# A change to a kernel

A Trainium2 kernel in raw Bass. Each change is traced through the code before it is run; then its result is given, and at the end why.

## The inputs

From the reference program:

~~~python
kernel_name = 'mk_vit_tower_d1_tok_img768_r4_afa6cb'
~~~

The reference program's inputs, by name, type and shape:

~~~text
x: float32 [8, 3, 128, 128]
L0_tok_ln_gamma: float32 [3840]
L0_tok_ln_beta: float32 [3840]
L0_tok_w: float32 [3840, 192]
L0_tok_b: float32 [192]
L0_attn_qkv_w: float32 [576, 192]
L0_attn_qkv_b: float32 [576]
L0_attn_out_w: float32 [192, 192]
L0_attn_out_b: float32 [192]
L0_ffn_router_w: float32 [8, 192]
L0_ffn_w1: float32 [8, 192, 768]
L0_ffn_b1: float32 [8, 768]
L0_ffn_w2: float32 [8, 768, 192]
L0_ffn_b2: float32 [8, 192]
~~~

## The kernel

This version passes the check below. Parts that the changes do not touch are left out, as marked.

~~~python
from contextlib import ExitStack
import concourse.bass as bass
from concourse import mybir
F32 = mybir.dt.float32
F32R = mybir.dt.float32r
U32 = mybir.dt.uint32
ALU = mybir.AluOpType
ACT = mybir.ActivationFunctionType
AX_X = mybir.AxisListType.X
P = 128
PATCH = 16
LN_EPS = 1e-5
# ... lines 13 to 15 left out
def vit_tower(nc, x, tok_gamma, tok_beta, tok_w, tok_b, qkv_w, qkv_b, out_w, out_b,
              router_w, w1, b1, w2, b2, out):
    B, C, IMG, _ = x.shape
    D = tok_w.shape[1]
    E, _, F = w1.shape
    GRID = IMG // PATCH
    S = GRID * GRID
    T = B * S
    TT = T // P
    HD = D // HEADS
    NK = S // STRIDE
    SHIFTS = 5
    FEAT = SHIFTS * C * PATCH * PATCH
    QR = PATCH // 2
    REM = D - P
    FC = F // P
    SPAN = 3 * D + D + E
    OUT0, ROUT0 = 3 * D, 4 * D
    WROWS = 96
    HALO = 112
    NX = 8
    LMH = 2 * D + 2
    HIGH0 = D + 2
    STAGE = 2 * F + FC * D
    assert (D, HD, S, T, E, F) == (192, 16, 64, 512, 8, 768)
    with ExitStack() as ctx:
        def sb(name, shape, dt=F32):
            return ctx.enter_context(nc.sbuf_tensor(name, shape, dt))
        def sem(name):
            return ctx.enter_context(nc.semaphore(name))
        ps = ctx.enter_context(nc.psum_tensor("ps", [P, 8, 512], F32))
        BAND0 = 160
        band = sb("band", [P, 432])
        from_right = sb("from_right", [P, P])
        from_left = sb("from_left", [P, P])
# ... lines 51 to 56 stand in the diff
        group = sb("group", [P, 16])
        group8 = sb("group8", [P, 8])
        tri = sb("tri", [P, NK, 8])
        tri_p = sb("tri_p", [P, NK, 8])
# ... lines 61 to 66 left out
        iota_e = sb("iota_e", [P, E])
        early = sb("early", [P, C * QR * IMG + 2 * GRID * HALO])
        img = early[:, 0:C * QR * IMG].rearrange("p (c q w) -> p c q w", c=C, q=QR)
        halo_g = early[:, C * QR * IMG:].rearrange("p (k w r) -> p k w r", k=2, w=GRID)
        gb_nat = sb("gb_nat", [P, 2, 3, SHIFTS * C])
        gb = sb("gb", [P, 2, SHIFTS, 3 * C])
        gb_halo = sb("gb_halo", [P, 2, 2])
        shifted = sb("shifted", [P, SHIFTS * 2 * C * D])
        wsh = shifted[:, :].rearrange("p (s h n) -> p s h n", s=SHIFTS, h=2)
        merge = sb("merge", [P, (2 * C + 4) * D])
        w_sum = merge[:, 0:2 * C * D].rearrange("p (h c n) -> p h c n", h=2, c=C)
        w_halo = merge[:, 2 * C * D:(2 * C + 2) * D].rearrange("p (k n) -> p k n", k=2)
        wm_halo = merge[:, (2 * C + 2) * D:].rearrange("p (k n) -> p k n", k=2)
        big_r = sb("big_r", [P, 2 * NX * T], F32R)
        xh = big_r[:, 0:NX * T].rearrange("p (k t) -> p k t", k=NX)
        xl = big_r[:, NX * T:].rearrange("p (k t) -> p k t", k=NX)
        sq = sb("sq", [P, 3, 2, T])
        halo = sb("halo", [P, 4 * T])
        x_halo = halo[:, 0:2 * T].rearrange("p (k t) -> p k t", k=2)
        sq_halo = halo[:, 2 * T:].rearrange("p (k t) -> p k t", k=2)
        W1H, W1L, W1R, W2S = 0, F, 2 * F, 3 * F
        wsplit = [sb(f"wsplit{i}", [P, 3 * F + FC * 2 * D], F32R) for i in range(2)]
        wlmh = wsplit[1][:, 0:NX * LMH].rearrange("p (k n) -> p k n", k=NX)
        stage0 = sb("stage0", [P, STAGE])
        staged = [stage0[:, :], early[:, 0:STAGE]]
        mcol = sb("mcol", [P, 2, 2])
        u_part = sb("u_part", [P, D])
        u_sum = sb("u_sum", [P, D])
        bias_row = sb("bias_row", [P, D])
        tokb_row = sb("tokb_row", [1, D])
        qkvb_row = sb("qkvb_row", [P, 3 * D])
        outb_row = sb("outb_row", [P, D])
        st4 = sb("st4", [P, 6, TT])
        h_raw = sb("h", [P, TT * D])
        h = h_raw[:, :].rearrange("p (t d) -> p t d", t=TT)
# ... lines 102 to 107 stand in the diff
        wat = sb("wat", [P, 3, SPAN], F32R)
        b1raw = sb("b1raw", [E * FC, P])
        b1t = sb("b1t", [P, E * FC])
        b2sb = sb("b2sb", [E, D])
# ... lines 112 to 126 left out
        G, TG = 2, 2 * P
        prod = halo[:, 0:4 * D].rearrange("p (r s n) -> p r s n", r=2, s=2)
        part_sum = [a.rearrange("p (r t n) -> p r t n", r=2, t=2) for a in (halo[:, 4 * D:8 * D], raw[:, 8 * D:12 * D])]
        ptsb = halo[0:WROWS, 3 * T:4 * T]
# ... lines 131 to 136 stand in the diff
        pr = sb("pr", [P, TT, NS, HEADS])
        mx = sb("mx", [P, TT, HEADS])
        den = sb("den", [P, TT, HEADS])
        rden = sb("rden", [P, TT, HEADS])
# ... lines 141 to 149 left out
        lg = sb("lg", [P, TT, E])
# ... lines 151 to 156 left out
        gt = halo[0:E, 0:T].rearrange("e (t p) -> e t p", t=TT)
        lgt = halo[0:E, T:2 * T]
        d_gb, d_halo_w, d_tokb, d_rows, d_small, d_bqk, d_out = (
            sem(n) for n in ("d_gb", "d_halo_w", "d_tokb", "d_rows", "d_small", "d_bqk", "d_out"))
        d_img = [sem(f"d_img{c}") for c in range(C)]
        d_wsh = [[sem(f"d_wsh{half}_{s}") for s in range(SHIFTS)] for half in range(2)]
        d_stage = [sem("d_stage0"), sem("d_stage1")]
        s_prevps, s_prev = sem("s_prevps"), sem("s_prev")
        c_edge, c_pick, c_halo0, c_gath0, c_pool, c_band, c_shiftm, c_ones, c_mask, c_euler = (
            sem(n) for n in ("c_edge", "c_pick", "c_halo0", "c_gath0", "c_pool", "c_band", "c_shiftm", "c_ones",
                             "c_mask", "c_euler"))
        s_gbps, s_gb, s_m, s_gather = (sem(n) for n in ("s_gbps", "s_gb", "s_m", "s_gather"))
        s_tile = [sem(f"s_tile{c}") for c in range(C)]
        s_xt, s_xhi, s_xlo, s_xsq = (sem(n) for n in ("s_xt", "s_xhi", "s_xlo", "s_xsq"))
        s_ht, s_hcopy, s_hedge, s_hhi, s_hlo, s_hsq = (
            sem(n) for n in ("s_ht", "s_hcopy", "s_hedge", "s_hhi", "s_hlo", "s_hsq"))
# ... lines 173 to 178 stand in the diff
        s_nt, s_nhi, s_nlo = (sem(n) for n in ("s_nt", "s_nhi", "s_nlo"))
        s_qt, s_qtsb, s_kst, s_ktsb, s_kbd = (sem(n) for n in ("s_qt", "s_qtsb", "s_kst", "s_ktsb", "s_kbd"))
        s_vssb, s_vps, s_vbd = (sem(n) for n in ("s_vssb", "s_vps", "s_vbd"))
        s_tok, s_vtok, s_qk = (sem(n) for n in ("s_tok", "s_vtok", "s_qk"))
        s_prod, s_near, s_sps, s_sc, s_mx, s_sub, s_exp, s_rden = (
            sem(n) for n in ("s_prod", "s_near", "s_sps", "s_sc", "s_mx", "s_sub", "s_exp", "s_rden"))
        s_ptps, s_pt, s_pv, s_nvp, s_nv, s_pvn, s_ao, s_aodup = (
            sem(n) for n in ("s_ptps", "s_pt", "s_pv", "s_nvp", "s_nv", "s_pvn", "s_ao", "s_aodup"))
        s_vbias, s_row, s_at, s_ahi, s_alo, s_op, s_h2 = (
            sem(n) for n in ("s_vbias", "s_row", "s_at", "s_ahi", "s_alo", "s_op", "s_h2"))
        s_n2t, s_n2hi, s_n2lo = (sem(n) for n in ("s_n2t", "s_n2hi", "s_n2lo"))
        s_rl, s_rlsb, s_rt, s_gsub, s_gexp, s_gtop, s_gidx, s_gate = (
            sem(n) for n in ("s_rl", "s_rlsb", "s_rt", "s_gsub", "s_gexp", "s_gtop", "s_gidx", "s_gate"))
        s_gtps, s_gt, s_b2, s_b2add = (sem(n) for n in ("s_gtps", "s_gt", "s_b2", "s_b2add"))
        s_mm1, s_gelu, s_ghi, s_glo, s_mm2 = (sem(n) for n in ("s_mm1", "s_gelu", "s_ghi", "s_glo", "s_mm2"))
        s_w1hi, s_w2hi, s_w1m, s_w1lo, s_w2lo = (
            sem(n) for n in ("s_w1hi", "s_w2hi", "s_w1m", "s_w1lo", "s_w2lo"))
        s_evl, s_acc, s_dve = (sem(n) for n in ("s_evl", "s_acc", "s_dve"))
# ... lines 197 to 203 stand in the diff
        PTB, PVB, ATB, OB, N2B = (6, 2), (0, 1), (3, 4), (5, 6), (7, 4)
        RB = 5
        EARLY = 2
        LAG = 3
        HPB = [0, 1, 2, 3]
        GTB = HPB[(2 * FC - LAG - 1) % 4]
        AB = [4, 5, 6, 7]
        WGROUPS = [(0, 0, 4, 0), (1, 0, 4, 0), (0, 4, 4, 384), (1, 4, 4, 384)]
        XGROUPS = 2 * C
# ... lines 213 to 216 left out
        def loads_of(half, s):
            lo = half * P + OFF[s]
            return 16 * len(pieces(max(0, lo), min(2 * P, lo + P)))
        def gather_halo(k):
# ... lines 221 to 225 left out
                                  px[:, 1:GRID, :, :, 0]).then_inc(s_gather, 1)
            nc.vector.tensor_copy(halo_g[:, k, :, 64:HALO].rearrange("p w (c x) -> p w c x", c=C),
                                  px[:, :, :, q_edge, :]).then_inc(s_gather, 1)
        GATHERS = 3
# ... lines 230 to 235 stand in the diff
                                    ALU.subtract).then_inc(s_w1m, 1)
            pool.wait_ge(s_w1m, e + 1)
# ... lines 238 to 243 stand in the diff
            nc.gpsimd.tensor_tensor(w2v[:, :, 0:D], st[:, 2 * F:].rearrange("p (c n) -> p c n", c=FC),
                                    w2v[:, :, D:].bitcast(F32), ALU.subtract).then_inc(s_w2lo, 1)
        def copy(o, a):
            return nc.scalar.activation(o, a, ACT.Copy)
        def split_high(slot, part):
            st, ws = staged[slot], wsplit[slot]
            if part < 2:
                to = (W1H, W1R)[part]
                copy(ws[:, to:to + F], st[:, part * F:(part + 1) * F]).then_inc(s_w1hi, 1)
            else:
                c = slice((part - 2) * FC // 2, (part - 1) * FC // 2)
                copy(ws[:, W2S:].rearrange("p (c n) -> p c n", c=FC)[:, c, D:],
                     st[:, 2 * F:].rearrange("p (c n) -> p c n", c=FC)[:, c]).then_inc(s_w2hi, 1)
        def small_dmas(sp):
            def every(ap):
                return ap.unsqueeze(0).broadcast_to([P, ap.shape[0]])
            sp.dma_start(wraw[:, 0:6, 0:D], qkv_w.rearrange("(n p) d -> p n d", p=WROWS)).then_inc(d_small, 16)
            sp.dma_start(wraw[:, 6:8, 0:D], out_w.rearrange("(n p) d -> p n d", p=WROWS)).then_inc(d_small, 16)
            sp.dma_start(wraw[0:E, 8, 0:D], router_w).then_inc(d_small, 16)
            sp.dma_start(b1raw[:], b1.rearrange("e (c p) -> (e c) p", p=P)).then_inc(d_small, 16)
# ... lines 264 to 273 left out
        def triple(dst, x_of, w_of, x_stationary):
            order = ((0, 0), (0, 1), (1, 0), (2, 2), (3, 2)) if x_stationary else \
                ((0, 0), (1, 0), (0, 1), (2, 2), (3, 2))
            for n, (a, b) in enumerate(order):
                lhs, rhs = (x_of(a), w_of(b)) if x_stationary else (w_of(b), x_of(a))
                mm = nc.tensor.matmul(dst, lhs, rhs, start=(n == 0), stop=(n == 4))
            return mm
        HALO_W_DMAS = 3 * C
        def load_expert(sp, e, slot):
            st = staged[slot]
# ... lines 284 to 290 left out
        STAGE_DMAS = 4
        @block.sync
        def _(sp):
# ... lines 294 to 331 left out
        def _(pool):
# ... lines 333 to 357 left out
            nc.gpsimd.memset(ones_f[:], 1.0).then_inc(c_ones, 1)
            nc.gpsimd.memset(euler[:], 2.718281828459045).then_inc(c_euler, 1)
            nc.gpsimd.memset(neg_half[:], -0.5).then_inc(c_ones, 1)
# ... lines 361 to 379 left out
            then(nc.gpsimd.tensor_tensor(group8[:], group[:, 0:8], group[:, 8:16], ALU.add))
# ... lines 381 to 383 left out
            then(nc.gpsimd.tensor_tensor(tri_p[:], tri[:],
                                         group8[:, :].unsqueeze(1).broadcast_to([P, NK, 8]), ALU.mult))
            then(nc.gpsimd.memset(near[:], 0.0))
            then(nc.gpsimd.affine_select(out=near[:], in_=near[:], compare_op=ALU.not_equal, fill=NEG,
                                         base=0, pattern=[[-1, 2], [-8, 16]], channel_multiplier=1))
            then(nc.gpsimd.affine_select(out=near[:, 1], in_=near[:, 1], compare_op=ALU.not_equal, fill=NEG,
# ... lines 390 to 396 stand in the diff
                                        neg_half[:, 0:2], ALU.pow).then_inc(s_rs, 1)
            pool.wait_ge(c_ones, 3)
            for g in range(G):
                ts = slice(2 * g, 2 * g + 2)
                pool.wait_ge(s_stat, g + 1)
                nc.gpsimd.tensor_tensor(st4[:, 5, ts], st4[:, 4, ts], neg_half[:, ts], ALU.pow).then_inc(s_pow, 1)
# ... lines 403 to 408 stand in the diff
            nc.gpsimd.tensor_tensor(hb[:], h[:], const_row[:, :].unsqueeze(1).broadcast_to([P, TT, D]),
                                    ALU.add).then_inc(s_hb, 1)
            def near_values(g):
                ts = slice(2 * g, 2 * g + 2)
                pool.wait_ge(s_exp, g + 1)
                for s in range(2):
                    nc.gpsimd.tensor_tensor(part_sum[g][:, s].rearrange("p t (g d) -> p t g d", d=HD),
                                            kv[:, ts, s, D:].rearrange("p t (g d) -> p t g d", d=HD),
                                            pr[:, ts, NK + s].unsqueeze(3).broadcast_to([P, 2, HEADS, HD]),
                                            ALU.mult).then_inc(s_nvp, 1)
                pool.wait_ge(s_nvp, 2 * g + 2)
                nc.gpsimd.tensor_tensor(part_sum[g][:, 0], part_sum[g][:, 0], part_sum[g][:, 1],
                                        ALU.add).then_inc(s_nv, 1)
# ... lines 422 to 430 left out
            split_low(pool, 1, 1)
            with pool.Fori(1, E // 2) as i:
                for slot in range(2):
                    split_low(pool, i * 2 + slot, slot)
        @block.scalar
        def _(act):
            gv = tok_gamma.rearrange("(h p k) -> p h k", h=2, k=SHIFTS * C)
            bv = tok_beta.rearrange("(h p k) -> p h k", h=2, k=SHIFTS * C)
            act.dma_start(gb_nat[:, :, 0, :], gv).then_inc(d_gb, 16)
            act.dma_start(gb_nat[:, :, 1, :], bv).then_inc(d_gb, 16)
            act.wait_ge(d_img[1], 16)
            retile(copy, 1)
            for g in range(XGROUPS):
# ... lines 444 to 450 stand in the diff
                        dst = sq[:, c]
                    dst = dst.rearrange("p k (b y w) -> p k b y w", b=B, w=GRID)[:, :, :, :, 4 * wh:4 * wh + 4]
                    nc.scalar.activation(dst, src, ACT.Copy if out_t is xh else ACT.Square).then_inc(s_done, 1)
            for k in range(2):
                for wh in range(2):
                    act.wait_ge(s_ht, 2 * k + wh + 1)
                    src = ps[:, HB[2 * k + wh], :].rearrange("p (w y h b) -> p h b y w", w=4, b=B, h=2)
                    dst = x_halo[:, k].rearrange("p (b y w) -> p b y w", b=B, y=GRID)[:, :, :, 4 * wh:4 * wh + 4]
                    copy(dst[0:64], src[0:64, k]).then_inc(s_hcopy, 1)
                    to, of = ((1, 0), (0, 1))[k]
                    rows = GRID - 1
                    copy(dst[64:HALO, :, to:to + rows], src[64:HALO, 1 - k, :, of:of + rows]).then_inc(s_hcopy, 1)
            act.wait_ge(s_hcopy, 8)
            act.wait_ge(s_hedge, 2)
            copy(xh[0:HALO, 2 * C:NX], x_halo[0:HALO]).then_inc(s_hhi, 1)
            nc.scalar.activation(sq_halo[0:HALO], x_halo[0:HALO], ACT.Square).then_inc(s_hsq, 1)
# ... lines 467 to 492 stand in the diff
                     ps[:, banks[g], :].rearrange("p (k t) -> p k t", k=2)).then_inc(done, 1)
            def transposed_q(g):
                cols = slice(g * TG, (g + 1) * TG)
                act.wait_ge(s_qt, g + 1)
# ... lines 497 to 500 left out
            def token_major(t):
                act.wait_ge(s_tok, t + 1)
                copy(kv[:, t, 0, D:], ps[:, 3 * (t % 2) + 2, 0:D]).then_inc(s_vtok, 1)
            def previous(t):
                act.wait_ge(s_prevps, t + 1)
                copy(kv[:, t, 1], ps[:, PREVB[t % 2], 0:2 * D]).then_inc(s_prev, 1)
            def exponentials(g):
                act.wait_ge(s_sub, g + 1)
                nc.scalar.activation(pr[:, 2 * g:2 * g + 2], sc[:, 2 * g:2 * g + 2], ACT.Exp,
                                     scale=float(HD) ** -0.5).then_inc(s_exp, 1)
            def transposed_p(g):
                act.wait_ge(s_ptps, g + 1)
                copy(ptsb[:, g * TG:(g + 1) * TG], ps[0:WROWS, PTB[g], 0:TG]).then_inc(s_pt, 1)
            def last_columns_again(which, g, dst):
                for t in (2 * g, 2 * g + 1):
                    act.wait_ge(s_n, which * TT + t + 1)
                    copy(dst[:, t, D:], dst[:, t, P:D]).then_inc(s_ndup, 1)
# ... lines 518 to 528 left out
            copy(v_s[:], ps[0:S, KB, 2 * S:2 * S + D]).then_inc(s_vssb, 1)
# ... lines 530 to 549 left out
            def pair(i, last):
                for j in range(2 * FC):
                    k, f, slot = i * (2 * FC) + j, j % FC, j // FC
# ... lines 553 to 556 left out
                    copy(g_hi[:, j % NG], gf[:, j % NG]).then_inc(s_ghi, 1)
                    if last and slot == 1:
                        continue
                    if f == 1:
                        act.wait_ge(d_stage[1 - slot], (i + 1 + slot) * (16 * STAGE_DMAS))
# ... lines 562 to 567 left out
        def _(pe):
            pe.wait_ge(d_gb, 32)
            pe.wait_ge(c_ones, 1)
            pe.wait_ge(c_pool, 3)
# ... lines 572 to 574 left out
            dst = ps[:, 0, 0:2 * (SHIFTS - 1) * 9].rearrange("p (h s k) -> p s h k", h=2, s=SHIFTS - 1)
            for s, m in enumerate((from_right[:], from_left[:])):
                nc.tensor.matmul(dst[:, s].rearrange("p h (k c) -> p h k c", c=C), m,
                                 gb_nat[:, :, :, (s + 1) * C:(s + 2) * C], start=True, stop=True)
            for s, half, mats in ((2, 0, ((1, PATCH - P), (0, PATCH))), (2, 1, ((1, PATCH),)),
                                  (3, 0, ((0, -PATCH),)), (3, 1, ((0, P - PATCH), (1, -PATCH)))):
                for n, (of, by) in enumerate(mats):
                    mm = nc.tensor.matmul(dst[:, s, half], shift(by), gb_nat[:, of, :, (s + 1) * C:(s + 2) * C],
                                          start=(n == 0), stop=(n == len(mats) - 1))
            mm.then_inc(s_gbps, 1)
            for g in range(XGROUPS):
                c, wh = g // 2, g % 2
                pe.wait_ge(s_tile[c], 1)
                for w in range(4):
                    wx = 4 * wh + w
                    mm = nc.tensor.transpose(ps[:, XB[g], w * P:(w + 1) * P],
# ... lines 591 to 597 stand in the diff
                nc.tensor.matmul(dst, pick_left[:, left:left + HALO], gb_nat[:, :, 0:2, C + c],
                                 start=(c == 0), stop=False)
                nc.tensor.matmul(dst, pick_right[:, right:right + HALO], gb_nat[:, :, 0:2, 2 * C + c],
                                 start=False, stop=False)
            for c in range(C):
                above = BAND0 - 64 - PATCH * c
                nc.tensor.matmul(dst[:, 0:2], band[0:PATCH, above:above + HALO], gb_nat[0:PATCH, 0, 0:2, 3 * C + c],
                                 start=False, stop=False)
            for c in range(C):
                below = PICK0 - 64 - PATCH * c
                mm = nc.tensor.matmul(dst[:, 2:4], pick_last[:, below:below + HALO], gb_nat[:, 1, 0:2, 4 * C + c],
                                      start=False, stop=(c == C - 1))
            mm.then_inc(s_gbps, 1)
            pe.wait_ge(s_gather, 2 * GATHERS)
            for n in range(4):
                k, wh = n // 2, n % 2
                pe.wait_ge(s_xsq, n + 1)
                pe.wait_ge(s_xlo, n + 1)
                for w in range(4):
                    mm = nc.tensor.transpose(ps[0:HALO, HB[n], w * P:(w + 1) * P], halo_g[:, k, 4 * wh + w, :], ident)
                mm.then_inc(s_ht, 1)
            def rows(ch):
                return slice(0, P if ch < 2 * C else HALO)
            def embed(ch, t):
                tok = slice(t * P, (t + 1) * P)
                nc.tensor.matmul(ps[:, EMB0 + t, 0:LMH], xh[rows(ch), ch, tok], wlmh[rows(ch), ch, :],
                                 start=(ch == 0), stop=False)
                return nc.tensor.matmul(ps[:, EMB0 + t, D:LMH], xl[rows(ch), ch, tok], wlmh[rows(ch), ch, D:],
                                        start=False, stop=(ch == NX - 1))
# ... lines 627 to 656 stand in the diff
            for ch in range(C):
# ... lines 658 to 690 stand in the diff
            for ch in range(C, NX):
                mm = weight_sums(ch)
            mm.then_inc(s_emb, 1)
            for g in range(G):
                for t in (2 * g, 2 * g + 1):
# ... lines 696 to 701 stand in the diff
                        t = 2 * g + n
                        if r == 0:
                            pe.wait_ge(ready, count(t))
                        elif again:
                            pe.wait_ge(again, count(t))
                        mm = nc.tensor.transpose(ps[:, banks[g], r * TG + n * P:r * TG + (n + 1) * P],
                                                 src[:, t, r * P:(r + 1) * P], ident)
                mm.then_inc(done, 1)
            pe.wait_ge(s_watlo, 4)
# ... lines 711 to 713 left out
            for n, (col, part) in enumerate(((0, 0), (0, 1), (1, 2))):
                mm = nc.tensor.matmul(ps[:, UB, 0:D], bias_v[:, col:col + 1].broadcast_to([P, P]),
                                      wat[:, part, OUT0:OUT0 + D].bitcast(F32), start=(n == 0), stop=(n == 2))
            mm.then_inc(s_vbias, 1)
# ... lines 718 to 721 left out
            def transposed_q(g):
                cols = slice(g * TG, (g + 1) * TG)
                triple(ps[:, QB, 0:TG], nx(cols), wx_(slice(0, P)), False)
                triple(ps[:, QB, TG:2 * TG], nx(cols), wx_(slice(P, 2 * P)), False).then_inc(s_qt, 1)
            def token_major(t):
# ... lines 727 to 732 left out
                triple(ps[:, b0 + 2, 0:D], nx(own), wx_(slice(2 * D, 3 * D)), True).then_inc(s_tok, 1)
# ... lines 734 to 760 left out
            def strided_scores(g):
                pe.wait_ge(s_qtsb, 2 * g + 2)
                pe.wait_ge(s_kbd, 2)
                for b in range(4 * g, 4 * g + 4):
                    tok = slice(b * S, (b + 1) * S)
# ... lines 766 to 769 left out
                    mm = nc.tensor.matmul(ps[rows, SB[g], c0 + 64:c0 + 96], qt[0:REM, 1, tok],
                                          kbd_b[0:REM, b].rearrange("p g j -> p (g j)"), start=True, stop=True)
                mm.then_inc(s_sps, 1)
            def repeated_v(n):
                for b in (2 * n, 2 * n + 1):
                    mm = nc.tensor.matmul(ps[0:WROWS, VB[n], (b % 2) * D:(b % 2 + 1) * D],
# ... lines 776 to 790 left out
            for g in range(G):
                pe.wait_ge(s_vbd, 2 * g + 2)
                pe.wait_ge(s_exp, g + 1)
                for n in range(2):
                    mm = nc.tensor.transpose(ps[0:WROWS, PTB[g], n * P:(n + 1) * P],
# ... lines 796 to 798 left out
                for b in range(4 * g, 4 * g + 4):
                    n = b // 2 % 2
                    mm = nc.tensor.matmul(ps[b % 2 * S:(b % 2 + 1) * S, PVB[g], n * D:(n + 1) * D],
# ... lines 802 to 805 left out
            for g in range(G):
                pe.wait_ge(s_ahi, g + 1)
                pe.wait_ge(s_alo, g + 1)
                for n in range(2):
                    tok = slice((2 * g + n) * P, (2 * g + n + 1) * P)
                    mm = triple(ps[:, OB[g], n * D:(n + 1) * D], lambda a: aot[:, a, tok],
# ... lines 812 to 814 left out
            def layer1(i, j):
                ws = wsplit[j // FC]
# ... lines 817 to 822 left out
            def layer2(i, j):
                f, slot = j % FC, j // FC
# ... lines 825 to 828 left out
                for t in range(TT):
                    tok = slice(t * P, (t + 1) * P)
# ... lines 831 to 839 left out
            for g in range(G):
# ... lines 841 to 845 left out
                for j in range(EARLY):
                    if (g, j) == (0, 1):
                        transposes(1, n2, s_n, lambda t: TT + t + 1, N2B, s_n2t, s_ndup)
                    mm = triple(ps[:, HPB[j], cols], lambda a: n2t[:, a, cols],
# ... lines 850 to 853 left out
            for t in range(TT):
                mm = nc.tensor.transpose(ps[:, 7, t * E:(t + 1) * E], lgt[:, t * P:(t + 1) * P], ident[0:E, 0:E])
# ... lines 856 to 861 left out
            def steps(i, last):
                for j in range(2 * FC):
# ... lines 864 to 871 left out
                    if last and j == 2 * FC - LAG - 1:
                        pe.wait_ge(s_gate, 1)
                        for t in range(TT):
                            mm = nc.tensor.transpose(ps[0:E, HPB[j % 4], t * P:(t + 1) * P], gates[:, t], ident)
                        mm.then_inc(s_gtps, 1)
# ... lines 877 to 883 left out
        def _(dve):
            def tt(o, a, b, op):
                return nc.vector.tensor_tensor(o, a, b, op)
            for edge in (wsh[0:32, 2, 0], wsh[0:32, 4, 0], wsh[96:P, 1, 1], wsh[96:P, 3, 1]):
                nc.vector.memset(edge, 0.0).then_inc(c_edge, 1)
            nc.vector.memset(w_halo[:], 0.0).then_inc(c_halo0, 1)
# ... lines 890 to 894 left out
            nc.vector.tensor_copy(gb[:, :, 1:], ps[:, 0, 0:2 * (SHIFTS - 1) * 9]
                                  .rearrange("p (h s k) -> p h s k", h=2, s=SHIFTS - 1)).then_inc(s_gb, 1)
            nc.vector.tensor_copy(gb[:, :, 0].rearrange("p h (k c) -> p h k c", c=C),
                                  gb_nat[:, :, :, 0:C]).then_inc(s_gb, 1)
            dve.wait_ge(s_gb, 2)
# ... lines 900 to 905 stand in the diff
            nc.vector.tensor_copy(wlmh[0:HALO, 2 * C:NX, D:D + 2],
                                  ones_f[0:HALO, 0:4].rearrange("p (k n) -> p k n", k=2)).then_inc(s_m, 1)
            nc.vector.tensor_copy(ones_r[:], ones_f[:]).then_inc(s_m, 1)
            dve.wait_ge(c_gath0, 1)
# ... lines 910 to 912 left out
            halo_rows = x_halo[64:HALO].rearrange("p k (b y w) -> p k b y w", b=B, y=GRID)
            nc.vector.memset(halo_rows[:, 0, :, 0], 0.0).then_inc(s_hedge, 1)
            nc.vector.memset(halo_rows[:, 1, :, GRID - 1], 0.0).then_inc(s_hedge, 1)
            for g in range(XGROUPS):
                c, wh = g // 2, g % 2
                dve.wait_ge(s_xt, g + 1)
                src = ps[:, XB[g], :].rearrange("p (w y k b) -> p k b y w", w=4, k=2, b=B)
                def part(tensor):
# ... lines 921 to 935 stand in the diff
                    for c in range(C):
                        src = wsh[:, s, half, c * D:(c + 1) * D]
                        dst = w_sum[:, half, c]
                        gam = gb[:, half, s, c:c + 1]
                        if s == 0:
                            ins = nc.vector.tensor_scalar(dst, src, gam, None, ALU.mult)
                        else:
                            dve.wait_ge(s_merge, half * C * SHIFTS + (s - 1) * C + c + 1)
                            ins = nc.vector.scalar_tensor_tensor(out=dst, in0=src, scalar=gam, in1=dst,
                                                                 op0=ALU.mult, op1=ALU.add)
                        ins.then_inc(s_merge, 1)
                if half == 1:
                    dve.wait_ge(d_halo_w, 16 * HALO_W_DMAS)
                    for k in range(2):
                        nc.vector.tensor_scalar(wm_halo[0:HALO, k], w_halo[0:HALO, k], gb_halo[0:HALO, k, 0:1],
                                                None, ALU.mult).then_inc(s_merge, 1)
                dve.wait_ge(s_whi, half + 1)
                ch = slice(half * C, half * C + C)
                tt(wlmh[:, ch, 0:D], w_sum[:, half], wlmh[:, ch, HIGH0:].bitcast(F32),
                   ALU.subtract).then_inc(s_wlo, 1)
# ... lines 956 to 959 left out
            dve.wait_ge(s_whi, 3)
            ch = slice(2 * C, NX)
            tt(wlmh[0:HALO, ch, 0:D], wm_halo[0:HALO], wlmh[0:HALO, ch, HIGH0:].bitcast(F32),
               ALU.subtract).then_inc(s_wlo, 1)
# ... lines 964 to 968 left out
            dve.wait_ge(c_mask, E)
            link(nc.vector.tensor_reduce(mask[:, 0:NK], tri_p[:], AX_X, ALU.add))
            link(nc.vector.tensor_reduce(mask[:, NK:], near[:], AX_X, ALU.min))
            def small_low_parts(groups):
                for n in groups:
                    rem, _, _, col = WGROUPS[n]
                    width = 384 if col == 0 else SPAN - 384
                    dve.wait_ge(s_wathi, n + 1 + (n == 3))
# ... lines 977 to 984 stand in the diff
            def patch_statistics(g):
                ts = slice(2 * g, 2 * g + 2)
                dve.wait_ge(s_emb, g + 2)
                link(nc.vector.tensor_scalar(st4[:, 0, ts].unsqueeze(2), ps[:, EMB0 + 2 * g:EMB0 + 2 * g + 2, D:D + 1],
                                             -1.0 / FEAT, None, ALU.mult))
                dve.wait_ge(s_meansq, 1)
                link(tt(st4[:, 2, ts], st4[:, 0, ts], st4[:, 0, ts], ALU.mult))
                link(tt(st4[:, 3, ts], st4[:, 1, ts], st4[:, 2, ts], ALU.subtract))
                nc.vector.tensor_scalar(st4[:, 4, ts], st4[:, 3, ts], LN_EPS, None, ALU.add).then_inc(s_stat, 1)
            def less_mean(g):
                for t in (2 * g, 2 * g + 1):
                    nc.vector.scalar_tensor_tensor(out=t_a[:, t], in0=u_sum[:], scalar=st4[:, 0, t:t + 1],
                                                   in1=ps[:, EMB0 + t, HIGH0:LMH], op0=ALU.mult,
                                                   op1=ALU.add).then_inc(s_t1, 1)
                for t in (2 * g, 2 * g + 1):
                    dve.wait_ge(s_t1, t + 1)
                    tt(t_a[:, t], t_a[:, t], ps[:, EMB0 + t, 0:D], ALU.add).then_inc(s_t2, 1)
            def embedding(g):
                dve.wait_ge(s_pow, g + 1)
                for t in (2 * g, 2 * g + 1):
                    dve.wait_ge(s_t2, t + 1)
                    nc.vector.scalar_tensor_tensor(out=h[:, t], in0=t_a[:, t], scalar=st4[:, 5, t:t + 1],
                                                   in1=bias_row[:], op0=ALU.mult, op1=ALU.add).then_inc(s_h, 1)
            def statistics(which, g, src, ready, count):
                for t in (2 * g, 2 * g + 1):
                    dve.wait_ge(ready, count(t))
                    nc.vector.bn_stats(bn[:, which, t], src[:, t]).then_inc(s_bn, 1)
# ... lines 1012 to 1015 left out
                nc.vector.tensor_scalar(ve[:, which, 2 * g:2 * g + 2].unsqueeze(2), mv[:, which, 2 * g:2 * g + 2, 1:2],
                                        LN_EPS, None, ALU.add).then_inc(s_ve, 1)
            def normalised(which, g, src, dst):
                dve.wait_ge(s_rs, which * G + g + 1)
                for t in (2 * g, 2 * g + 1):
                    nc.vector.tensor_scalar(dst[:, t, 0:D], src[:, t], mv[:, which, t, 0:1],
                                            rs[:, which, t:t + 1], ALU.subtract, ALU.mult).then_inc(s_n, 1)
            def low_parts(g, hi_ready, banks, dst, done):
                dve.wait_ge(hi_ready, g + 1)
                cols = slice(g * TG, (g + 1) * TG)
                tt(dst[:, 1:4:2, cols], ps[:, banks[g], :].rearrange("p (k t) -> p k t", k=2),
                   dst[:, 0:4:2, cols].bitcast(F32), ALU.subtract).then_inc(done, 1)
            patch_statistics(0)
            dve.wait_ge(s_urow, 1)
            less_mean(0)
            dve.wait_ge(s_bias, 1)
            embedding(0)
            statistics(0, 0, h, s_h, lambda t: t + 1)
# ... lines 1034 to 1039 stand in the diff
            normalised(0, 1, h, n1)
            dve.wait_ge(s_vbias, 1)
            dve.wait_ge(d_rows, 16 * 2)
            tt(const_row[:], ps[:, UB, 0:D], outb_row[:], ALU.add).then_inc(s_row, 1)
            low_parts(1, s_nhi, NTB, nt, s_nlo)
            def biased_q_k(t):
                dve.wait_ge(s_tok, t + 1)
                tt(qkv[:, t, 0:2 * D], ps[:, 3 * (t % 2), 0:2 * D], qkvb_row[:, 0:2 * D], ALU.add).then_inc(s_qk, 1)
            def near_scores(t):
                dve.wait_ge(s_qk, t + 1)
                dve.wait_ge(s_prev, t + 1)
                tt(prod[:, t % 2], kv[:, t, :, 0:D], qkv[:, t, 0:D].unsqueeze(1).broadcast_to([P, 2, D]),
                   ALU.mult).then_inc(s_prod, 1)
                dve.wait_ge(s_prod, t + 1)
                nc.vector.tensor_reduce(sc[:, t, NK:],
                                        prod[:, t % 2].rearrange("p s (g d) -> p s g d", d=HD), AX_X,
                                        ALU.add).then_inc(s_near, 1)
            def key_blocks():
                dve.wait_ge(s_ktsb, 2)
                for kbd, m, n, gs_ in ((kbd_a, P, 0, 8), (kbd_b, REM, 1, 4)):
                    tt(kbd[0:m],
                       kts[0:m, n].rearrange("p (b j) -> p b j", b=B).unsqueeze(2).broadcast_to([m, B, gs_, NK]),
                       head_of_row[0:m, 0:gs_].unsqueeze(1).unsqueeze(3).broadcast_to([m, B, gs_, NK]),
                       ALU.mult).then_inc(s_kbd, 1)
            def v_blocks(n):
                dve.wait_ge(s_vps, n + 1)
                tt(vbd[0:WROWS, 2 * n:2 * n + 2].rearrange("p b (g d) -> p b g d", d=HD),
                   ps[0:WROWS, VB[n], 0:2 * D].rearrange("p (b g d) -> p b g d", b=2, d=HD),
                   head_of_key[0:WROWS, :].unsqueeze(1).unsqueeze(3).broadcast_to([WROWS, 2, HEADS, HD]),
                   ALU.mult).then_inc(s_vbd, 1)
            def scores(g):
# ... lines 1071 to 1074 left out
                tt(sc[:, ts, 0:NK], ps[:, SB[g], 0:2 * HEADS * NK]
                   .rearrange("p (t g j) -> p t j g", t=2, j=NK), m4[:, :, 0:NK], ALU.add).then_inc(s_sc, 1)
                tt(sc[:, ts, NK:], sc[:, ts, NK:], m4[:, :, NK:], ALU.add).then_inc(s_sc, 1)
# ... lines 1078 to 1222 left out
~~~

## The check

Each version is built for the chip and then run in the instruction-level simulator with its race detector on. The run must end, and the outputs must be finite and agree with the reference within bounds. A version can fail by a data race, a semaphore race, a deadlock, NaN or inf, wrong values, a read of memory that it has not written, or a refusal by the build. The simulator fills memory that was never written with NaN and refuses most reads of bytes that still belong to an earlier tile.

## Change 1, to the kernel above

~~~diff
--- before.py
+++ after.py
@@ -51,6 +51,7 @@
         ident = band[:, BAND0:BAND0 + P]
         ones_f = sb("ones_f", [P, P])
         ones_r = sb("ones_r", [P, P], F32R)
+        first_rows = sb("first_rows", [P, 1])
         neg_half = sb("neg_half", [P, 4])
         table_in = sb("table_in", [P, 1])
         euler = sb("euler", [P, TT])
@@ -102,6 +103,7 @@
         PICK0, PICKW = HALO - QR, 2 * HALO - QR
         pick_left, pick_right, pick_last = (h_raw[:, n * PICKW:(n + 1) * PICKW] for n in range(3))
         t_a = sb("t_a", [P, TT, D])
+        beta_part = t_a[:, 0]
         raw = sb("raw", [P, 9 * 2 * P])
         wraw = raw[0:WROWS, :].rearrange("p (n d) -> p n d", n=9)
         hb = raw[:, 0:TT * D].rearrange("p (t d) -> p t d", t=TT)
@@ -131,6 +133,7 @@
         qt = sq[:, 0, :, :]
         kts = sq[:, 1, 0, 0:2 * S].rearrange("p (k n) -> p k n", k=2)
         kbd_a = sq[:, 1, 1, :].rearrange("p (b g j) -> p b g j", b=B, g=8)
+        sq_part = sq[:, 2, 1, :]
         kbd_b = sq[:, 2, 0, 0:B * 4 * NK].rearrange("p (b g j) -> p b g j", b=B, g=4)
         NS = NK + 2
         sc = sb("sc", [P, TT, NS, HEADS])
@@ -173,6 +176,7 @@
         s_merge, s_whi, s_wlo = (sem(n) for n in ("s_merge", "s_whi", "s_wlo"))
         s_wdup, s_watps, s_wathi, s_watlo = (sem(n) for n in ("s_wdup", "s_watps", "s_wathi", "s_watlo"))
         s_beta, s_bias, s_emb, s_sumsq, s_meansq = (sem(n) for n in ("s_beta", "s_bias", "s_emb", "s_sumsq", "s_meansq"))
+        s_first, s_betapart, s_sqpart = (sem(n) for n in ("s_first", "s_betapart", "s_sqpart"))
         s_stat, s_pow, s_u, s_urow = (sem(n) for n in ("s_stat", "s_pow", "s_u", "s_urow"))
         s_t1, s_t2, s_h, s_hb = (sem(n) for n in ("s_t1", "s_t2", "s_h", "s_hb"))
         s_bn, s_mv, s_ve, s_rs, s_n, s_ndup = (sem(n) for n in ("s_bn", "s_mv", "s_ve", "s_rs", "s_n", "s_ndup"))
@@ -197,7 +201,7 @@
         block = ctx.enter_context(nc.Block())
         XB = [1, 2, 3, 4, 5, 6]
         HB = [1, 2, 3, 4]
-        WB = [5, 6, 5, 6]
+        WB = [5, 6, 7, 5]
         EMB0, SQB, UB, BETAB = 1, 6, 0, 7
         NTB, QB, KB, VB, SB = (5, 6), 7, 6, (0, 2, 3, 5), (6, 7)
         PREVB = (1, 4)
@@ -230,6 +234,9 @@
         def retile(copy_op, c):
             copy_op(tiles[c], img[:, c].rearrange("p q (w x) -> p w q x", x=PATCH)).then_inc(s_tile[c], 1)
         def split_low(pool, e, slot):
+            split_low_w1(pool, e, slot)
+            split_low_w2(pool, e, slot)
+        def split_low_w1(pool, e, slot):
             st, ws = staged[slot], wsplit[slot]
             pool.wait_ge(s_w1hi, e * 2 + 1)
             nc.gpsimd.tensor_tensor(ws[:, W1L:W1L + F], st[:, 0:F], ws[:, W1H:W1H + F].bitcast(F32),
@@ -238,6 +245,9 @@
             pool.wait_ge(s_w1hi, e * 2 + 2)
             nc.gpsimd.tensor_tensor(ws[REM:P, W1R:W1R + F], st[REM:P, F:2 * F],
                                     ws[REM:P, W1R:W1R + F].bitcast(F32), ALU.subtract).then_inc(s_w1lo, 1)
+            pool.wait_ge(s_w1lo, e + 1)
+        def split_low_w2(pool, e, slot):
+            st, ws = staged[slot], wsplit[slot]
             pool.wait_ge(s_w1lo, e + 1)
             pool.wait_ge(s_w2hi, e * 2 + 2)
             w2v = ws[:, W2S:].rearrange("p (c n) -> p c n", c=FC)
@@ -390,7 +400,8 @@
                                          base=0, pattern=[[-S, 16]], channel_multiplier=1))
             for e in range(E):
                 nc.gpsimd.memset(iota_e[:, e:e + 1], float(e)).then_inc(c_mask, 1)
-            split_low(pool, 0, 0)
+            pool.wait_ge(s_wlo, 3)
+            split_low_w1(pool, 0, 0)
             def rstd(which, g):
                 pool.wait_ge(s_ve, which * G + g + 1)
                 nc.gpsimd.tensor_tensor(rs[:, which, 2 * g:2 * g + 2], ve[:, which, 2 * g:2 * g + 2],
@@ -403,6 +414,7 @@
                 if g == 0:
                     rstd(0, 0)
             rstd(0, 1)
+            split_low_w2(pool, 0, 0)
             pool.wait_ge(s_row, 1)
             pool.wait_ge(s_h, TT)
             pool.wait_ge(s_watps, 4)
@@ -444,7 +456,7 @@
                 c, wh = g // 2, g % 2
                 act.wait_ge(s_xt, g + 1)
                 src = ps[:, XB[g], :].rearrange("p (w y k b) -> p k b y w", w=4, k=2, b=B)
-                for out_t, s_done in ((xh, s_xhi), (sq, s_xsq))[c == C - 1:]:
+                for out_t, s_done in ((xh, s_xhi), (sq, s_xsq)):
                     if out_t is xh:
                         dst = xh[:, c:2 * C:C, :]
                     else:
@@ -467,26 +479,38 @@
             act.wait_ge(d_small, 16 * SMALL_DMAS)
             copy(wraw[:, 0:8, D:], wraw[:, 0:8, P:D]).then_inc(s_wdup, 1)
             copy(wraw[0:E, 8, D:], wraw[0:E, 8, P:D]).then_inc(s_wdup, 1)
-            for half in range(2):
+            def merged_high(half):
                 act.wait_ge(s_merge, C * SHIFTS * (half + 1))
                 copy(wlmh[:, half * C:half * C + C, HIGH0:], w_sum[:, half]).then_inc(s_whi, 1)
-            act.wait_ge(s_merge, 2 * C * SHIFTS + 2)
-            copy(wlmh[0:HALO, 2 * C:NX, HIGH0:], wm_halo[0:HALO]).then_inc(s_whi, 1)
-            for n, (rem, _, _, col) in enumerate(WGROUPS):
+            def small_high(n):
+                rem, _, _, col = WGROUPS[n]
                 act.wait_ge(s_watps, n + 1)
                 width = 384 if col == 0 else SPAN - 384
                 copy(wat[:, 2 if rem else 0, col:col + width], ps[:, WB[n], 0:width]).then_inc(s_wathi, 1)
-                if n == 1:
-                    act.wait_ge(d_stage[0], 16 * STAGE_DMAS)
-                    split_high(0, 0)
-                    split_high(0, 1)
+            merged_high(0)
+            act.wait_ge(s_beta, 1)
+            copy(beta_part, ps[:, BETAB, 0:D]).then_inc(s_betapart, 1)
+            act.wait_ge(s_sumsq, 1)
+            copy(sq_part, ps[:, SQB, :]).then_inc(s_sqpart, 1)
+            act.wait_ge(s_beta, 2)
+            copy(bias_row[:], ps[:, BETAB, 0:D]).then_inc(s_bias, 1)
+            nc.scalar.activation(st4[:, 1], ps[:, BETAB, 400:400 + 2 * TT:2], ACT.Copy,
+                                 scale=1.0 / FEAT).then_inc(s_meansq, 1)
+            small_high(0)
+            small_high(1)
+            act.wait_ge(d_stage[0], 16 * STAGE_DMAS)
+            split_high(0, 0)
+            merged_high(1)
+            act.wait_ge(s_merge, 2 * C * SHIFTS + 2)
+            copy(wlmh[0:HALO, 2 * C:NX, HIGH0:], wm_halo[0:HALO]).then_inc(s_whi, 1)
+            small_high(2)
+            split_high(0, 1)
+            act.wait_ge(s_emb, 1)
+            copy(u_part[:], ps[:, UB, 0:D]).then_inc(s_u, 1)
+            small_high(3)
             copy(b1t[:], ps[:, WB[3], 400:400 + E * FC]).then_inc(s_wathi, 1)
             split_high(0, 2)
             split_high(0, 3)
-            act.wait_ge(s_emb, 1)
-            copy(u_part[:], ps[:, UB, 0:D]).then_inc(s_u, 1)
-            act.wait_ge(s_beta, 1)
-            copy(bias_row[:], ps[:, BETAB, 0:D]).then_inc(s_bias, 1)
             def high_parts(g, ps_ready, banks, dst, done):
                 act.wait_ge(ps_ready, g + 1)
                 copy(dst[:, 0:4:2, g * TG:(g + 1) * TG],
@@ -591,7 +615,8 @@
                                              tiles[c][:, wx].rearrange("p q x -> p (q x)"), ident)
                 mm.then_inc(s_xt, 1)
             pe.wait_ge(c_pick, 4)
-            dst = ps[0:HALO, BETAB, 0:4]
+            pe.wait_ge(s_gb, 1)
+            dst = ps[0:HALO, UB, 0:4]
             for c in range(C):
                 left = PICK0 - QR * c
                 right = left - C * QR
@@ -627,30 +652,65 @@
             def weight_sums(ch):
                 return nc.tensor.matmul(ps[:, UB, 0:LMH], ones_r[rows(ch), :], wlmh[rows(ch), ch, :],
                                         start=(ch == 0), stop=(ch == NX - 1))
-            def beta_products(half, s):
-                for c in range(C):
-                    nc.tensor.matmul(ps[:, BETAB, 0:D], gb[:, half, s, C + c:C + c + 1].broadcast_to([P, P]),
-                                     wsh[:, s, half, c * D:(c + 1) * D], start=(half + s + c == 0), stop=False)
+            n_beta = [0]
+            BETAS = 2 * C * SHIFTS + 3
+            def beta_product(column, rows_of_w):
+                n = n_beta[0]
+                n_beta[0] += 1
+                tile = slice(n % 4 * 32, n % 4 * 32 + 32)
+                return nc.tensor.matmul(ps[tile, BETAB, 0:D], column.broadcast_to([column.shape[0], 32]), rows_of_w,
+                                        start=(n < 4), stop=(n >= BETAS - 4))
+            def small_transposes(n):
+                rem, r0, nr, _ = WGROUPS[n]
+                for r in range(nr):
+                    mm = nc.tensor.transpose(ps[:, WB[n], r * WROWS:(r + 1) * WROWS],
+                                             wraw[:, r0 + r, rem * P:(rem + 1) * P], ident[0:WROWS, 0:WROWS])
+                if r0:
+                    mm = nc.tensor.transpose(ps[:, WB[n], 384:384 + E], wraw[0:E, 8, rem * P:(rem + 1) * P],
+                                             ident[0:E, 0:E])
+                if n == 3:
+                    mm = nc.tensor.transpose(ps[:, WB[n], 400:400 + E * FC], b1raw[:], ident[0:E * FC, 0:E * FC])
+                mm.then_inc(s_watps, 1)
+            pe.wait_ge(s_gb, 2)
+            for half in range(2):
+                for s in range(SHIFTS):
+                    pe.wait_ge(d_wsh[half][s], loads_of(half, s))
+                    for c in range(C):
+                        beta_product(gb[:, half, s, C + c:C + c + 1], wsh[:, s, half, c * D:(c + 1) * D])
             pe.wait_ge(s_gb, 3)
+            pe.wait_ge(c_ones, 3)
+            pe.wait_ge(d_halo_w, 16 * HALO_W_DMAS)
+            for k in range(2):
+                beta_product(gb_halo[0:HALO, k, 1:2], w_halo[0:HALO, k])
+            pe.wait_ge(d_tokb, 16)
+            beta_product(ones_f[0:1, 0:1], tokb_row[:]).then_inc(s_beta, 1)
             pe.wait_ge(s_m, 1)
             pe.wait_ge(s_xsq, XGROUPS)
             pe.wait_ge(s_hsq, 1)
             pe.wait_ge(s_xlo, XGROUPS)
+            for n in range(NX):
+                tile = slice(n % 4 * 32, n % 4 * 32 + 32)
+                if n < 2 * C:
+                    c, half = n % C, n // C
+                    mm = nc.tensor.matmul(ps[tile, SQB, :], mcol[:, half, 0:1].broadcast_to([P, 32]), sq[:, c, half],
+                                          start=(n < 4), stop=(n >= 4))
+                else:
+                    mm = nc.tensor.matmul(ps[tile, SQB, :], ones_f[0:HALO, 0:32], sq_halo[0:HALO, n - 2 * C],
+                                          start=False, stop=True)
+            mm.then_inc(s_sumsq, 1)
+            pe.wait_ge(s_first, 1)
+            pe.wait_ge(s_betapart, 1)
+            nc.tensor.matmul(ps[:, BETAB, 0:D], first_rows[:, 0:1].broadcast_to([P, P]), beta_part,
+                             start=True, stop=True)
+            pe.wait_ge(s_wdup, 2)
+            small_transposes(0)
+            pe.wait_ge(s_sqpart, 1)
             for t in range(TT):
-                tok = slice(t * P, (t + 1) * P)
-                for c in range(C):
-                    for half in range(2):
-                        nc.tensor.matmul(ps[:, SQB, 2 * t:2 * t + 2], sq[:, c, half, tok], mcol[:, half, :],
-                                         start=(c + half == 0), stop=False)
-                for k in range(2):
-                    mm = nc.tensor.matmul(ps[:, SQB, 2 * t:2 * t + 2], sq_halo[0:HALO, k, tok], ones_f[0:HALO, 0:2],
-                                          start=False, stop=(k == 1))
-            mm.then_inc(s_sumsq, 1)
-            for s in range(SHIFTS):
-                pe.wait_ge(d_wsh[0][s], loads_of(0, s))
-                beta_products(0, s)
+                mm = nc.tensor.matmul(ps[:, BETAB, 400 + 2 * t:402 + 2 * t], sq_part[:, t * P:(t + 1) * P],
+                                      first_rows[:, 0:1].broadcast_to([P, 2]), start=True, stop=True)
+            mm.then_inc(s_beta, 1)
+            small_transposes(1)
             pe.wait_ge(s_hcopy, 8)
-            pe.wait_ge(s_xlo, XGROUPS)
             pe.wait_ge(s_xhi, XGROUPS)
             pe.wait_ge(s_m, 4)
             pe.wait_ge(s_wlo, 1)
@@ -658,33 +718,9 @@
                 weight_sums(ch)
                 for t in range(TT):
                     embed(ch, t)
-            for s in range(SHIFTS):
-                pe.wait_ge(d_wsh[1][s], loads_of(1, s))
-                beta_products(1, s)
-            pe.wait_ge(d_halo_w, 16 * HALO_W_DMAS)
-            for k in range(2):
-                nc.tensor.matmul(ps[:, BETAB, 0:D], gb_halo[0:HALO, k, 1:2].broadcast_to([HALO, P]),
-                                 w_halo[0:HALO, k], start=False, stop=False)
-            pe.wait_ge(d_tokb, 16)
-            nc.tensor.matmul(ps[:, BETAB, 0:D], ones_f[0:1, :], tokb_row[:], start=False, stop=True).then_inc(s_beta, 1)
-            def small_transposes(groups):
-                for n in groups:
-                    rem, r0, nr, _ = WGROUPS[n]
-                    if n >= 2:
-                        pe.wait_ge(s_watlo, n - 1)
-                    for r in range(nr):
-                        mm = nc.tensor.transpose(ps[:, WB[n], r * WROWS:(r + 1) * WROWS],
-                                                 wraw[:, r0 + r, rem * P:(rem + 1) * P], ident[0:WROWS, 0:WROWS])
-                    if r0:
-                        mm = nc.tensor.transpose(ps[:, WB[n], 384:384 + E], wraw[0:E, 8, rem * P:(rem + 1) * P],
-                                                 ident[0:E, 0:E])
-                    if n == 3:
-                        mm = nc.tensor.transpose(ps[:, WB[n], 400:400 + E * FC], b1raw[:], ident[0:E * FC, 0:E * FC])
-                    mm.then_inc(s_watps, 1)
-            pe.wait_ge(s_wdup, 2)
+            pe.wait_ge(s_bias, 1)
             pe.wait_ge(s_meansq, 1)
-            small_transposes((0, 1))
-            small_transposes((2, 3))
+            small_transposes(2)
             pe.wait_ge(s_wlo, 3)
             pe.wait_ge(s_hhi, 1)
             pe.wait_ge(s_hlo, 1)
@@ -696,6 +732,8 @@
                     for ch in range(C, NX):
                         mm = embed(ch, t)
                 mm.then_inc(s_emb, 1)
+            pe.wait_ge(s_watlo, 1)
+            small_transposes(3)
             def transposes(g, src, ready, count, banks, done, again=None):
                 for r in range(2):
                     for n in range(2):
@@ -900,6 +938,8 @@
             nc.vector.tensor_reduce(mcol[:], gb[:, :, :, 6:8].rearrange("p h s k -> p h k s"), AX_X,
                                     ALU.add).then_inc(s_m, 1)
             dve.wait_ge(s_m, 1)
+            dve.wait_ge(c_pool, 2)
+            nc.vector.tensor_reduce(first_rows[:], band[:, BAND0:BAND0 + P:32], AX_X, ALU.add).then_inc(s_first, 1)
             nc.vector.tensor_copy(wlmh[:, 0:2 * C, D:D + 2].rearrange("p (h c) k -> p h c k", h=2),
                                   mcol[:, :, :].unsqueeze(2).broadcast_to([P, 2, C, 2])).then_inc(s_m, 1)
             dve.wait_ge(c_ones, 3)
@@ -921,15 +961,11 @@
                     return tensor[:, c:2 * C:C, :].rearrange("p k (b y w) -> p k b y w", b=B, w=GRID)[
                         :, :, :, :, 4 * wh:4 * wh + 4]
                 dve.wait_ge(s_xsq, g + 1)
-                if c == C - 1:
-                    nc.vector.tensor_copy(part(xh), src).then_inc(s_xhi, 1)
                 dve.wait_ge(s_xhi, g + 1)
                 tt(part(xl), src, part(xh).bitcast(F32), ALU.subtract).then_inc(s_xlo, 1)
             dve.wait_ge(s_gbps, 2)
             nc.vector.tensor_copy(gb_halo[0:HALO].rearrange("p k g -> p (k g)"),
-                                  ps[0:HALO, BETAB, 0:4]).then_inc(s_gb, 1)
-            dve.wait_ge(s_sumsq, 1)
-            nc.vector.tensor_scalar(st4[:, 1], ps[:, SQB, 0:2 * TT:2], 1.0 / FEAT, None, ALU.mult).then_inc(s_meansq, 1)
+                                  ps[0:HALO, UB, 0:4]).then_inc(s_gb, 1)
             for half in range(2):
                 for s in range(SHIFTS):
                     dve.wait_ge(d_wsh[half][s], loads_of(half, s))
@@ -977,8 +1013,7 @@
                     rows = slice(REM, P) if rem else slice(0, P)
                     tt(wat[rows, 2 if rem else 1, col:col + width], ps[rows, WB[n], 0:width],
                        wat[rows, 2 if rem else 0, col:col + width].bitcast(F32), ALU.subtract).then_inc(s_watlo, 1)
-            small_low_parts((0, 1))
-            small_low_parts((2, 3))
+            small_low_parts((0, 1, 2))
             dve.wait_ge(s_emb, 1)
             dve.wait_ge(s_u, 1)
             tt(u_sum[:], ps[:, UB, HIGH0:LMH], u_part[:], ALU.add).then_inc(s_urow, 1)
@@ -1034,6 +1069,7 @@
             patch_statistics(1)
             normalised(0, 0, h, n1)
             less_mean(1)
+            small_low_parts((3,))
             low_parts(0, s_nhi, NTB, nt, s_nlo)
             embedding(1)
             statistics(0, 1, h, s_h, lambda t: t + 1)
~~~

### Trace

1. Hunks in order.
 - `first_rows` [P,1]; `beta_part` = `t_a[:, 0]`; `sq_part` = `sq[:, 2, 1, :]`; three semaphores.
 - `WB` becomes [5,6,7,5].
 - `split_low` is cut into w1 and w2. Pool waits `s_wlo` 3 before w1, and w2 moves after `rstd(0, 1)`.
 - ACT writes `xh` for all channels, and its middle section is reordered with the new copies.
 - PE: the halo gb sums move from BETAB (7) to UB (0). Beta and square sums use four 32-row output tiles, then fold with `first_rows`. `small_transposes` are spread out.
 - DVE: builds `first_rows`, drops its `xh` and mean-square work, and moves low part 3 after `less_mean(1)`.

2. Is `first_rows` right and written in time? `band[:, BAND0:BAND0 + P:32]` takes four identity columns, so the row sum is 1 on partitions 0, 32, 64, 96 and 0 elsewhere. DVE waits `c_pool` 2, while PE waits `c_pool` 3; the Pool lines behind those counts are left out. Independently, the earlier `gb` copy consumes PE products issued after `c_pool` 3, signalled by `s_gbps`; its own wait sits in left-out lines 890 to 894. PE waits `s_first` 1. No printed gap.

3. Do the beta sums cover everything? BETAS = 2*3*5+3 = 33. n=0..3 start tiles 0..3. A middle trip n=17 goes to tile 1 with both flags off. n=29..32 stop tiles 1,2,3,0. On the PSUM page of the Trainium skill, `first_mm` clears bank × written quadrants, so four open groups in four quadrants of bank 7 do not clear each other. Shapes: stationary [K,32], moving [K,192], output [32,192]. Starts 0/32/64/96 are the permitted column tiles. Sources: `gb` by `s_gb` 2, `gb_halo` by `s_gb` 3, `w_halo` by `d_halo_w`, `ones_f` by `c_ones` 3, `tokb_row` by `d_tokb`, and `wsh` by `d_wsh`. All precede their reads.

4. Squares: n=0..5 select c=n%3, half=n//3, and n=6,7 are the halo chunks. Tiles 0..3 receive (0,4), (1,5), (2,6), (3,7). The first of each pair starts and the second stops, each output [32,512] filling bank 6. Bank 6 was XB[5]: `s_xlo` 6 ends DVE's read, `s_xsq` 6 ends ACT's square, and the xhi copy precedes xlo through `s_xhi`. Halo squares come by `s_hsq`.

5. Does `sq_part` overwrite an operand? `sq[:, 2, 1]` is the moving operand of n=5. ACT writes it after `s_sumsq`, carried by the later n=7, and the tensor page says matmuls complete in program order. `kbd_b` is `sq[:, 2, 0]`, disjoint. PE reads after `s_sqpart`.

6. Folding: `first_rows` broadcast [P,P] times `beta_part` sums four tile rows onto all 128 partitions. It overwrites bank 7 after `s_betapart`, which ends ACT's read. The token matmuls write 400+2t..402+2t, so 400..407, each [128,2]. Their start clears bits, not the finished bias at 0:192. `s_beta` 2 sits on the last. ACT then reads `bias_row` and four columns 400,402,404,406 scaled by 1/FEAT into `st4[:, 1]`, matching [P,4]. The values equal the old ones, and DVE waits `s_bias` and `s_meansq`.

7. `t_a[:, 0]`: `less_mean(0)` later overwrites it. DVE first passes `s_emb` 2, incremented by a PE matmul after the fold. Ordered.

8. Bank 0: the halo gb sums overwrite the area DVE copies into `gb`. `pe.wait_ge(s_gb, 1)` closes that, because the PSUM copy is the first `s_gb` increment and the vector queue is FIFO. `weight_sums` reuse bank 0 only after `s_gb` 3, the halo copy itself.

9. Banks of `WB`. Group 0 in bank 5: old XB[4], freed by `s_xlo` 6. Group 1 in bank 6: after `s_sqpart`. Group 2 in bank 7: after `s_bias` and `s_meansq`, so both ACT reads are done. Group 3 in bank 5: after `s_watlo` 1, the DVE subtract of group 0, which itself followed ACT's `s_wathi` 1.

10. Could `transposes(0, ...)` write NTB[0]=5 while DVE still reads group 3 there? `normalised(0, 0)` raises `s_n` before `small_low_parts((3,))`, so `s_n` alone would not hold it. The printed PE line after the definition is `pe.wait_ge(s_watlo, 4)`, and low part 3 is that fourth increment. It waits `s_wathi` 5, so ACT's wat and `b1t` reads are finished too. The call itself is in left-out lines after the definition; the printed order puts 4 ahead of at least lines 711 onward.

11. Deadlock walk. PE reaches `s_gb` 3, which DVE gives after its x parts without further PE work. ACT `merged_high(0)` needs `s_merge` 15 from DVE alone; `s_betapart`, `s_sqpart` follow PE increments already issued. PE then posts `s_watps` 1 and 2. `s_wlo` 1 follows `s_whi` 1, so PE does ch 0..2 and `small_transposes(2)`. ACT, past `small_high(1)` and the expert-0 load, does `merged_high(1)`; DVE has reached `s_merge` 30 and 32. `s_whi` 3 yields `s_wlo` 3, PE posts `s_emb` 1, and ACT gives `s_u`. DVE's low parts 0..2 need `s_wathi` 3, from `small_high(2)` before that. PE's group 3 needs `s_watlo` 1 only.

12. Pool: `s_wlo` 3 comes after `c_mask` was already raised, so DVE's mask step cannot form a cycle. `split_low_w1` needs `s_w1hi` 2, from `split_high(0, 1)` before ACT's `s_emb` wait. Then `s_stat` 1, `rstd(0, 0)`, `s_stat` 2 and `rstd(0, 1)` match DVE's order. w2 needs `s_w2hi` 2 from ACT's `split_high(0, 2)` and `(0, 3)`, after `small_high(3)`, which needs `s_watps` 4 and nothing from Pool's w2. DVE's low part 3 follows `normalised(0, 0)`, already served by `s_rs` 1. No cycle. The repeated `s_w1lo` wait in w1 is harmless for every e.

13. ACT's `xh` for c=2: bank 5 and 6 reads are xhi then xsq on ACT; DVE waits `s_xsq` and `s_xhi` g+1 before touching the bank, so no collision. Space grows by one small column; the total cannot be formed from printed lines.

14. Weighing: no fault emerges. The riskiest access is PE's rewrite of bank 5 after group 3, closed by `pe.wait_ge(s_watlo, 4)`; next is the bank 7 reuse, closed by `s_bias` and `s_meansq`. Remaining doubt lies in unseen lines and builder rules for 32-row tiles. The forecast is a pass.

Verdict before the run: it passes the check (chance of passing: 82 in 100).

### Result

The version passed the check. It also gave the right result on a Trainium2 chip.

## Why change 1 passed

A near version failed with a data race:

~~~text
RaceCondition: Serialization hazard (Pool instruction with Q7 core 0 reading SBUF partitions 64-79 then Pool instruction with Q7 core 4 reading SBUF partitions 64-79): the earlier instruction is Pool instruction #55 and engine Pool is only synchronized with Pool instructions through #54 when the current instruction issues; two Q7 cores both reading, or both writing, the same 16 SBUF partitions at the same time can corrupt data and hang the Pool engine (seen on trn2 hardware). Make the Pool engine wait for the earlier instruction's completion before it issues the current one.
Earlier instruction:
[cut]
~~~

From that version to this one:

~~~diff
--- before.py
+++ after.py
@@ -246,4 +246,5 @@
             nc.gpsimd.tensor_tensor(ws[REM:P, W1R:W1R + F], st[REM:P, F:2 * F],
                                     ws[REM:P, W1R:W1R + F].bitcast(F32), ALU.subtract).then_inc(s_w1lo, 1)
+            pool.wait_ge(s_w1lo, e + 1)
         def split_low_w2(pool, e, slot):
             st, ws = staged[slot], wsplit[slot]
~~~

The easiest place to break was Pool's queue, where `split_low` was cut in two. The last compute instruction of `split_low_w1` subtracts on `ws[REM:P, ...]`. REM = 192 - 128 = 64, so it starts at partition 64 and its Q7 core 0 handles partitions 64-79. A Pool instruction that starts at partition 0 gives 64-79 to core 4.

Before the cut, the w2 part came next and opened with `pool.wait_ge(s_w1lo, e + 1)`, so the subtract had finished. Now expert 0's w2 runs after `rstd(0, 1)`, and the next printed Pool compute instruction is the `pow` on `st4[:, 5, ts]`. Its waits on `c_ones` and `s_stat` concern other work. The added `pool.wait_ge(s_w1lo, e + 1)` at the end of `split_low_w1` is met only by the subtract's own increment.

The near version lacks that one line. Its message names core 0, then core 4, reading 64-79, with instruction #55 unfinished. The pair is likely the subtract and the `pow`; the text naming them is cut. The rule, from the message, is that Pool must wait for the earlier instruction's completion. The GPSIMD page also says consecutive Pool instructions are no barrier between cores. The passing version ran correctly on a chip.

The trace in hindsight. Steps 3 to 9 correctly close the PSUM bank reuse and the tile groups, and steps 11 and 12 the deadlock question.

The gap is in step 12. It calls the new wait "repeated" and "harmless for every e". The wait is harmless, and it only repeats w2's wait when w2 follows at once, but for expert 0 it is the only thing that holds the next Pool compute instruction, the first `pow` on `st4[:, 5, ts]`, behind the partition-64 subtract. No step asks which Q7 cores touch partitions 64-79, and step 14 names bank 5 as the riskiest access instead.

Step 2 partly rested on left-out lines about `c_pool`, step 10 on the left-out `transposes` call. The pass settles step 14's doubt about 32-row tiles.

To carry over. When a Pool helper is cut so that other Pool work can run between its parts, check whether the wait that opened the second part also guarded an instruction starting at a nonzero partition, since its Q7 cores are counted from that start. Such an instruction needs a completion wait or an explicit drain before the next Pool instruction in which other cores read the same partitions that it reads, or write the same partitions that it writes.
